# A change to a kernel

A Trainium2 kernel in Tile for eight cores. Each change is traced through the code before it is run; then its result is given, and at the end why.

## The inputs

From the reference program:

~~~python
kernel_name = 'mk_recurrent_d1_jaxref_r2_ae2d22'
~~~

The reference program's inputs, by name, type and shape, before any split over the cores:

~~~text
L0_attn_x: bfloat16 [4, 1024, 1024]
L0_attn_wq: bfloat16 [1024, 1024]
L0_attn_wk: bfloat16 [256, 1024]
L0_attn_wv: bfloat16 [256, 1024]
L0_attn_wo: bfloat16 [1024, 1024]
L0_ffn_in_gamma: bfloat16 [1024]
L0_ffn_in_beta: bfloat16 [1024]
L0_ffn_agg_w: bfloat16 [1024, 1024]
L0_ffn_agg_b: bfloat16 [1024]
L0_ffn_pn_gamma: bfloat16 [1024]
L0_ffn_pn_beta: bfloat16 [1024]
L0_ffn_d1_w: bfloat16 [1024, 4096]
L0_ffn_d1_b: bfloat16 [4096]
L0_ffn_d2_w: bfloat16 [4096, 1024]
L0_ffn_d2_b: bfloat16 [1024]
L0_ffn_bc_w: bfloat16 [1024, 1024]
L0_ffn_bc_b: bfloat16 [1024]
L0_ffn_gate_w: bfloat16 [1024, 1024]
L0_ffn_gate_b: bfloat16 [1024]
L0_ffn_out_gamma: bfloat16 [1024]
L0_ffn_out_beta: bfloat16 [1024]
~~~

## The kernel

This version passes the check below. Parts that the changes do not touch are left out, as marked.

~~~python
import ml_dtypes
import numpy as np
import concourse.bass as bass
from concourse import mybir
from concourse import dve_ops
from concourse.libnrt import ArmIdentity
from concourse.kernels.custom_comms.operand import get_peer_info
from concourse.masks import make_identity
BF = mybir.dt.bfloat16
F32 = mybir.dt.float32
OP = mybir.AluOpType
AF = mybir.ActivationFunctionType
AX = mybir.AxisListType
ENG = mybir.EngineType
GROUPS = [list(range(8))]
ISQ = float(1.0 / np.sqrt(32.0))
ARM_PA = {a.logical: a.pa for a in (ArmIdentity(k, n=128) for k in range(128))}
ALL8 = ("core_a", "core_b", "hbm")
def input_shard_spec():
    return {
        "L0_attn_x": (("core_a", "core_b"), None, None),
        "L0_attn_wq": ("hbm", None),
# ... lines 23 to 37 left out
def _tables():
    hd = 32
    theta = 1.0 / 10000.0 ** (np.arange(0, hd, 2, dtype=np.float32) / hd)
    fr = np.arange(1024, dtype=np.float32)[:, None] * theta[None, :]
    cos, sin = np.cos(fr), np.sin(fr)
    cT = np.repeat(cos.T, 2, axis=0)
    sT = np.repeat(sin.T, 2, axis=0)
    cT = np.tile(cT, (4, 1)).astype(np.float32)
    sT = np.tile(sT, (4, 1)).astype(np.float32)
    R = np.zeros((128, 128), np.float32)
    for i in range(64):
        R[2 * i + 1, 2 * i] = -1.0
        R[2 * i, 2 * i + 1] = 1.0
    W = np.zeros((128, 2, 2, 128), np.float32)
    for s in range(2):
        for q in range(128):
            k = s * 64 + q % 64
            W[q, s, 0, :] = np.where(np.arange(128) < k, -32768.0, 0.0)
            W[q, s, 1, :] = np.where(np.arange(128) >= k, 1.0, 0.0)
    W = W.reshape(128, 512)
    oh = np.zeros((8, 128, 4), np.float32)
    for r in range(8):
        oh[r, :, r // 2] = 1.0
    return cT, sT, R, W, oh
def kernel(tc, ins, outs):
    nc = tc.nc
    out = outs[0]
    V, A, G, PE, SP = nc.vector, nc.scalar, nc.gpsimd, nc.tensor, nc.sync
    cT, sT, R, W, oh = _tables()
    t_cos = nc.inline_tensor(cT, name="t_cos")
    t_sin = nc.inline_tensor(sT, name="t_sin")
    t_R = nc.inline_tensor(R, name="t_R")
    t_W = nc.inline_tensor(W, name="t_W")
    pad = np.zeros((2, 32, 1024), ml_dtypes.bfloat16)
    pad[0, 0, :] = 1.0
    t_pad = nc.inline_tensor(pad, name="t_pad")
    t_oh = nc.inline_tensor(oh, name="t_oh")
    recv = [nc.dram_tensor(f"recv_out{c}", [4, 256, 1024], BF) for c in range(4)]
# ... lines 76 to 83 left out
    ):
        TORD = [7, 0, 1, 2, 3, 4, 5, 6]
        xr = cp.tile([128, 8, 1024], BF, name="xr", tag="big")
        for t in TORD:
            SP.dma_start(out=xr[:, t, :], in_=x[t * 128:(t + 1) * 128, :])
        wkraw = cp.tile([128, 1024], BF, name="wkraw")
        A.dma_start(out=wkraw[:], in_=ins["L0_attn_wk"][:, :])
        wvraw = cp.tile([128, 1024], BF, name="wvraw")
        A.dma_start(out=wvraw[:], in_=ins["L0_attn_wv"][:, :])
        wqraw = cp.tile([128, 4, 1024], BF, name="wqraw", tag="braw")
        A.dma_start(out=wqraw[:], in_=ins["L0_attn_wq"].rearrange("(m p) f -> p m f", p=128))
        Rf = cp.tile([128, 128], F32, name="Rf")
        A.dma_start(out=Rf[:], in_=t_R[:, :])
        Wf = cp.tile([128, 512], F32, name="Wf")
        A.dma_start(out=Wf[:], in_=t_W[:, :])
# ... lines 99 to 101 left out
        ones_row = cp.tile([1, 128], BF, name="ones_row")
        V.memset(ones_row[:], 1.0)
        mhalf = cp.tile([128, 8], F32, name="mhalf")
        V.memset(mhalf[:], -0.5)
        ident = cp.tile([128, 128], BF, name="ident")
        make_identity(nc, ident[:])
        ones_f = cp.tile([128, 128], F32, name="ones_f")
        V.memset(ones_f[:], 1.0 / 1024.0)
        def colvec(nm, n):
            tl = cp.tile([128, n], BF, name="cv_" + nm)
            SP.dma_start(out=tl[:], in_=ins["L0_ffn_" + nm].rearrange("(k p) -> p k", p=128))
            return tl
        def load_w(nm, k):
            a = ins["L0_ffn_" + nm]
            tl = cp.tile([128, k, a.shape[1]], BF, name="w_" + nm, tag="w_" + nm.replace("bc", "agg"))
            SP.dma_start(out=tl[:], in_=a.rearrange("(k p) n -> p k n", p=128))
            return tl
# ... lines 119 to 121 left out
        cosT = cp.tile([128, 1024], F32, name="cosT")
        SP.dma_start(out=cosT[:], in_=t_cos[:, :])
        sinT = cp.tile([128, 1024], F32, name="sinT")
        SP.dma_start(out=sinT[:], in_=t_sin[:, :])
        ohs = cp.tile([128, 4], F32, name="ohs")
        SP.dma_start(out=ohs[:], in_=t_oh[bass.ds(pid, 1), :, :].rearrange("o p b -> p (o b)"))
        kaug = cp.tile([128, 4, 1024], BF, name="kaug")
        qaug = cp.tile([128, 8, 1024], BF, name="qaug")
# ... lines 130 to 134 left out
        png, pnb = colvec("pn_gamma", 8), colvec("pn_beta", 8)
        d1w = load_w("d1_w", 8)
        d1b = colvec("d1_b", 4)
        d2w = load_w("d2_w", 4)
        d2b = colvec("d2_b", 8)
        Rb = cp.tile([128, 128], BF, name="Rb")
        Wb = cp.tile([128, 512], BF, name="Wb")
        UL = Wb[:].rearrange("p (s w i) -> p s w i", s=2, w=2)
        def tpose(blocks, pool=None, tag="b"):
            pt = (pool or pb).tile([128, len(blocks) * 128], BF, name="pt", tag=tag)
            for i, b in enumerate(blocks):
                PE.transpose(pt[:, i * 128:(i + 1) * 128], b, ident[:])
            return pt
        wkT = cp.tile([128, 8, 128], BF, name="wkT")
        wvT = cp.tile([128, 8, 128], BF, name="wvT")
        wqT = cp.tile([128, 8, 512], BF, name="wqT", tag="bT")
        xnT = cp.tile([128, 8, 1024], BF, name="xnT")
        mv = cp.tile([128, 8, 2], F32, name="mv")
        rstd = cp.tile([128, 8], F32, name="rstd")
        def wq_tp(m):
            pt = tpose([wqraw[:, m, k * 128:(k + 1) * 128] for k in range(8)])
            A.copy(out=wqT[:, :, m * 128:(m + 1) * 128], in_=pt[:].rearrange("p (k o) -> p k o", k=8))
        def stats(t):
            st = wp.tile([128, 2, 6], F32, name="st", bufs=3)
            for i in range(2):
                V.bn_stats(out=st[:, i, :], in_=xr[:, t, i * 512:(i + 1) * 512])
            V.bn_aggr(out=mv[:, t, :], in_=st[:])
            ve = wp.tile([128, 1], F32, name="ve", bufs=3)
            V.tensor_scalar(out=ve[:], in0=mv[:, t, 1:2], scalar1=1e-5, scalar2=None, op0=OP.add)
            G.tensor_tensor(out=rstd[:, t:t + 1], in0=ve[:], in1=mhalf[:, 0:1], op=OP.pow)
        def norm(t):
            xn = wp.tile([128, 1024], BF, name="xn")
            V.tensor_scalar(out=xn[:], in0=xr[:, t, :], scalar1=mv[:, t, 0:1], scalar2=rstd[:, t:t + 1],
                            op0=OP.subtract, op1=OP.mult)
            pt = tpose([xn[:, k * 128:(k + 1) * 128] for k in range(8)])
            A.copy(out=xnT[:, :, t * 128:(t + 1) * 128], in_=pt[:].rearrange("p (k q) -> p k q", k=8))
        def rsqrt(dst, src, n, eps):
            ve2 = wp.tile([128, n], F32, name="ve2")
            V.tensor_scalar(out=ve2[:], in0=src, scalar1=eps, scalar2=None, op0=OP.add)
            G.tensor_tensor(out=dst, in0=ve2[:], in1=mhalf[:, 0:n], op=OP.pow)
        def ln_cols(src2, nb, gam, bet, dst):
# ... lines 176 to 181 left out
            mm = wp.tile([128, 2, nb], F32, name="mm")
            V.tensor_reduce(out=mm[:], in_=ps.rearrange("p (s k b) -> p s b k", s=2, k=8), axis=AX.X, op=OP.add)
            va = wp.tile([128, nb], F32, name="va")
            V.tensor_tensor(out=va[:], in0=mm[:, 0, :], in1=mm[:, 0, :], op=OP.mult)
            V.tensor_tensor(out=va[:], in0=mm[:, 1, :], in1=va[:], op=OP.subtract)
            rs = wp.tile([128, nb], F32, name="rs")
            rsqrt(rs[:], va[:], nb, 1e-6)
            tt = wp.tile([128, 8, nb], F32, name="lntt")
# ... lines 190 to 194 left out
            yield
        def gather_all(dst, src, expected=5000):
            with tc.collective(replica_groups=GROUPS, shared_outs=[dst], sems=1) as cc:
                inc = cc.remote_dma_broadcast_einops(dst, src, remote_sem=cc.sems[0], repeat="R p f -> S p R f")
                cc.wait_inc(cc.sems[0], inc, acquire=[dst], expected_ns=expected)
        late = {}
        accb = pa.tile([128, 512], F32, name="accb", tag="acc")
        def small_ps(*shape):
            n = int(np.prod(shape))
            v = accb[:, 400:400 + n]
            V.memset(v, 0.0)
            return v if len(shape) == 1 else v.rearrange("p (a b) -> p a b", b=shape[1])
        def ffn():
            xl = cp.tile([128, 2, 8, 1], F32, name="xl")
            V.tensor_copy(out=xl[:, 0], in_=xnT[:, :, 1023:1024])
            xln = cp.tile([128, 8, 1], BF, name="xln")
            yield from ln_cols(xl, 1, ing, inb, xln[:])
            ps = small_ps(4)
            for m in range(4):
                for k in range(8):
                    PE.matmul(ps[:, m:m + 1], lhsT=aggw[:, k, m * 128:(m + 1) * 128], rhs=xln[:, k, :],
                              start=False, stop=(k == 7), skip_group_check=True)
            yield
            late_loads()
            th0 = cp.tile([128, 4], F32, name="th0")
            V.tensor_tensor(out=th0[:], in0=ps, in1=aggb[:], op=OP.add)
            thall = cp.tile([128, 8, 4], F32, name="thall")
# ... lines 222 to 224 left out
            T2 = cp.tile([128, 2, 8, 4], F32, name="T2")
# ... lines 226 to 228 left out
            for step in range(4):
                tb = wp.tile([128, 8, 4], BF, name="tb")
# ... lines 231 to 237 left out
                hb = wp.tile([128, 4, 4], F32, name="hb")
                V.tensor_tensor(out=hb[:], in0=ps, in1=d1b[:].rearrange("p (k o) -> p k o", o=1).to_broadcast([128, 4, 4]), op=OP.add)
                hg = wp.tile([128, 4, 4], BF, name="hg")
                A.activation(out=hg[:], in_=hb[:], func=AF.Gelu)
                yield
                ps = small_ps(8, 4)
                for mo in range(8):
# ... lines 245 to 248 left out
                part = cp.tile([128, 32], F32, name=f"part{step}")
                V.tensor_copy(out=part[:], in_=ps.rearrange("p k b -> p (k b)"))
                allp = cp.tile([128, 8, 32], F32, name=f"allp{step}")
# ... lines 252 to 254 left out
                red = wp.tile([128, 8, 4], F32, name="red")
# ... lines 256 to 258 left out
            sel = wp.tile([128, 8, 4], F32, name="sel")
            V.tensor_tensor(out=sel[:], in0=T2[:, 0], in1=ohs[:].rearrange("p (o b) -> p o b", o=1).to_broadcast([128, 8, 4]), op=OP.mult)
            tsel = wp.tile([128, 8], F32, name="tsel")
            V.tensor_reduce(out=tsel[:], in_=sel[:], axis=AX.X, op=OP.add)
            trep = wp.tile([128, 8, 128], BF, name="trep", tag="xn")
            V.tensor_copy(out=trep[:], in_=tsel[:].rearrange("p (k o) -> p k o", o=1).to_broadcast([128, 8, 128]))
            yield
            ps = pf.tile([128, 512], F32, name="bcps", tag="f")
            for k in range(8):
                PE.matmul(ps[:], lhsT=trep[:, k, :], rhs=late["bcw"][:, k, :], start=(k == 0), stop=False)
            PE.matmul(ps[:], lhsT=ones_row[:], rhs=late["rows"][:, 1, :], start=False, stop=True)
            bch = cp.tile([128, 512], BF, name="bch")
            A.mul(out=bch[:], in_=ps[:], mul=0.5)
# ... lines 272 to 274 left out
            for _ in bulk_gen:
                yield
            oo = late["oo"]
            st2 = cp.tile([128, 8, 2], F32, name="st2")
            for t in TORD2:
                xnh = wp.tile([128, 512], BF, name="xnh")
                V.tensor_scalar(out=xnh[:], in0=xh[:, t, :], scalar1=mv[:, t, 0:1], scalar2=rstd[:, t:t + 1],
                                op0=OP.subtract, op1=OP.mult)
                o1 = wp.tile([128, 512], BF, name="o1")
                V.scalar_tensor_tensor(out=o1[:], in0=oo[:, t, :], scalar=1.0, in1=bch[:], op0=OP.add, op1=OP.mult)
                V.tensor_tensor(out=oo[:, t, :], in0=o1[:], in1=xnh[:], op=OP.add)
                st = wp.tile([128, 6], F32, name="st6")
# ... lines 287 to 289 left out
            stall = cp.tile([128, 8, 16], F32, name="stall")
# ... lines 291 to 293 left out
            stsel = cp.tile([128, 16, 8], F32, name="stsel")
            V.tensor_tensor(out=stsel[:].rearrange("p f (b h) -> p f b h", h=2), in0=stall[:].rearrange("p (b h) f -> p f b h", h=2),
                            in1=ohs[:].rearrange("p (x b y) -> p x b y", x=1, y=1).to_broadcast([128, 16, 4, 2]), op=OP.mult)
            stsum = cp.tile([128, 16], F32, name="stsum")
            V.tensor_reduce(out=stsum[:], in_=stsel[:], axis=AX.X, op=OP.add)
            ssv = stsum[:].rearrange("p (t s) -> p t s", s=2)
            gm = cp.tile([128, 8], F32, name="gm")
            gd = cp.tile([128, 8], F32, name="gd")
            gv = cp.tile([128, 8], F32, name="gv")
# ... lines 303 to 306 left out
            grs = cp.tile([128, 8], F32, name="grs")
# ... lines 308 to 311 left out
            for t in TORD2:
                u = wp.tile([128, 512], BF, name="u", bufs=3)
# ... lines 314 to 324 left out
        def silu(oo, t, u):
            th = wp.tile([128, 512], BF, name="th")
            A.activation(out=th[:], in_=u[:], func=AF.Tanh)
            V.scalar_tensor_tensor(out=oo[:, t, :], in0=th[:], scalar=1.0, in1=u[:], op0=OP.add, op1=OP.mult)
        def late_loads():
            gw = late["gw"] = load_w("gate_w", 8)
            rows = late["rows"] = cp.tile([1, 2, 512], BF, name="rows")
            SP.dma_start(out=rows[:, 0, :], in_=ins["L0_ffn_gate_b"].rearrange("(o n) -> o n", o=1))
            SP.dma_start(out=rows[:, 1, :], in_=ins["L0_ffn_bc_b"].rearrange("(o n) -> o n", o=1))
            late["bcw"] = load_w("bc_w", 8)
        def late_loads2():
            xh = late["xh"] = cp.tile([128, 8, 512], BF, name="xh")
            SP.dma_start(out=xh[:], in_=x.rearrange("(t p) f -> p t f", p=128)[:, :, bass.ds(hoff, 512)])
            og = late["og"] = cp.tile([128, 512], BF, name="og")
            ob = late["ob"] = cp.tile([128, 512], BF, name="ob")
            SP.dma_start(out=og[:], in_=ins["L0_ffn_out_gamma"].rearrange("(o n) -> o n", o=1).to_broadcast([128, 512]))
            SP.dma_start(out=ob[:], in_=ins["L0_ffn_out_beta"].rearrange("(o n) -> o n", o=1).to_broadcast([128, 512]))
        def late_loads3():
            woraw = late["woraw"] = cp.tile([128, 4, 2, 512], BF, name="woraw", tag="braw")
            wov = ins["L0_attn_wo"].rearrange("(m p) f -> p m f", p=128)
            SP.dma_start(out=woraw[:, :, 0, :], in_=wov[:, :, bass.ds(hoff, 512)])
            SP.dma_start(out=woraw[:, :, 1, :], in_=wov[:, :, bass.ds(ooff, 512)])
        def proj(wT_of_k):
            ps = pb.tile([128, 1024], F32, name="pj", tag="b")
            for c in range(2):
                cs = slice(c * 512, (c + 1) * 512)
                for k in range(8):
                    PE.matmul(ps[:, cs], lhsT=wT_of_k(k), rhs=xnT[:, k, cs], start=(k == 0), stop=(k == 7))
            raw = wp.tile([128, 1024], BF, name="qraw")
            A.copy(out=raw[:], in_=ps[:])
            t1 = wp.tile([128, 1024], F32, name="t1", bufs=1)
            V.tensor_tensor(out=t1[:], in0=ps[:], in1=cosT[:], op=OP.mult)
            return raw, t1
        def rope(raw, t1):
            ps2 = pb.tile([128, 1024], F32, name="pj2", tag="b")
            for c in range(2):
                cs = slice(c * 512, (c + 1) * 512)
                PE.matmul(ps2[:, cs], lhsT=Rb[:], rhs=raw[:, cs], start=True, stop=True)
            t2 = wp.tile([128, 1024], F32, name="t2", bufs=1)
            V.tensor_tensor(out=t2[:], in0=ps2[:], in1=sinT[:], op=OP.mult)
            qn = wp.tile([128, 1024], BF, name="qn")
            G.tensor_tensor(out=qn[:], in0=t1[:], in1=t2[:], op=OP.add)
            return qn
        def q_store(m, qn):
            for r in range(4):
                SP.dma_start(out=qaug[64 * (r % 2):64 * (r % 2) + 32, 2 * m + r // 2, :], in_=qn[32 * r:32 * r + 32, :])
        def qproj(m):
            return proj(lambda k: wqT[:, k, m * 128:(m + 1) * 128])
        GAP = 4
        TORD2 = [6, 7, 4, 5, 2, 3, 0, 1]
        ffn_gen = ffn()
        for raw_, dst in ((wkraw, wkT), (wvraw, wvT)):
            pt = tpose([raw_[:, k * 128:(k + 1) * 128] for k in range(8)])
            A.copy(out=dst[:].rearrange("p k o -> p (k o)"), in_=pt[:])
        for i in range(10):
            if i < 8:
                stats(TORD[i])
            if i == 1:
                V.tensor_copy(out=Rb[:], in_=Rf[:])
                V.tensor_copy(out=Wb[:], in_=Wf[:])
            if i >= 2:
                norm(TORD[i - 2])
            if i >= 4 and i < 8:
                wq_tp(i - 4)
            if i >= 4:
                next(ffn_gen)
        late_loads3()
        kraw = proj(lambda k: wkT[:, k, :])
        next(ffn_gen)
        V1 = cp.tile([128, 8, 4, 33], BF, name="V1")
        G.memset(V1[:, :, :, 32:33], 1.0)
        for hf in range(2):
            ps = pb.tile([128, 512], F32, name="pv", tag="b")
# ... lines 398 to 404 left out
        kn = rope(*kraw)
        for m in range(4):
            for s in range(2):
                SP.dma_start(out=kaug[64 * s:64 * s + 32, m, :], in_=kn[32 * m:32 * m + 32, :])
        next(ffn_gen)
        q0 = qproj(0)
        next(ffn_gen)
        next(ffn_gen)
        q_store(0, rope(*q0))
        late_loads2()
        q1 = qproj(1)
        next(ffn_gen)
        next(ffn_gen)
        q_store(1, rope(*q1))
        def bulk():
            for m in (2, 3):
                q = qproj(m)
                yield
                q_store(m, rope(*q))
                yield
            oo = late["oo"] = cp.tile([128, 8, 512], BF, name="oo", tag="big")
            for t in TORD2:
                ps = pf.tile([128, 512], F32, name="gps", tag="f")
                for k in range(8):
                    PE.matmul(ps[:], lhsT=xnT[:, k, t * 128:(t + 1) * 128], rhs=late["gw"][:, k, :], start=(k == 0), stop=False)
                PE.matmul(ps[:], lhsT=ones_row[:], rhs=late["rows"][:, 0, :], start=False, stop=True)
                A.activation(out=oo[:, t, :], in_=ps[:], func=AF.Tanh, scale=0.5)
                yield
            woT = late["woT"] = cp.tile([128, 8, 512], BF, name="woT", tag="bT")
            woraw = late["woraw"]
            for m in range(4):
                pt = tpose([woraw[:, m, k // 4, (k % 4) * 128:(k % 4 + 1) * 128] for k in range(8)], pf, "f")
                A.copy(out=woT[:, :, m * 128:(m + 1) * 128], in_=pt[:].rearrange("p (k o) -> p k o", k=8))
                yield
        bulk_gen = bulk()
        def to_partner(cc, dst, src):
            for arm in tc.SwitchCoreId([ENG.Pool], n=128):
                r = arm.logical % 8
                info = get_peer_info(arm.pa, ARM_PA[arm.logical - r + (r ^ 1)])
                nb = bin(info.peer_dma_mask).count("1")
                cc.remote_dma(dst, src, remote_sem=cc.sems[0], pid=info.peer_pid,
                              routing_id=info.peer_routing_id, dma_engine_mask=info.peer_dma_mask)
                cc.wait_inc(cc.sems[0], nb, acquire=[dst], expected_ns=4000)
        S_TILES = {
            0: [[(0, 0, 128, 0, True), (1, 0, 256, 128, True)]],
# ... lines 450 to 453 left out
        def s_units(c, p):
            m = p // 2
            mneg = wp.tile([128, 2, 2], BF, name="mneg", bufs=3)
            mxc = wp.tile([128, 2, 2, 2], F32, name="mxc") if c >= 2 else None
            for ci, chunk in enumerate(S_TILES[c]):
                ps = pb.tile([128, 2, 512], F32, name="S", tag="b")
                for t, k0, n, off, last in chunk:
                    for r in range(2):
                        PE.matmul(ps[:, r, off:off + n], lhsT=qaug[64 * r:64 * r + 64, p, t * 128:(t + 1) * 128],
                                  rhs=kaug[64 * r:64 * r + 64, m, k0:k0 + n], start=True, stop=not last,
                                  skip_group_check=True)
                    if last:
                        for s in range(2):
                            for r in range(2):
                                PE.matmul(ps[:, r, off + n - 128:off + n], lhsT=UL[64 * r:64 * r + 64, s, 0, :],
                                          rhs=UL[64 * r:64 * r + 64, s, 1, :], start=False, stop=(s == 1),
                                          skip_group_check=True)
                for t, k0, n, off, last in chunk:
                    q = t - 2 * c
                    dst = mxc[:, k0 // 512, :, q:q + 1] if c >= 2 else mneg[:, :, q:q + 1]
                    V.tensor_reduce(out=dst, in_=ps[:, :, off:off + n], axis=AX.X, op=OP.max, negate=True)
                if ci == len(S_TILES[c]) - 1:
                    if c >= 2:
                        V.tensor_tensor(out=mneg[:], in0=mxc[:, 0], in1=mxc[:, 1], op=OP.min)
                    for r in range(2):
                        for qt in range(2):
                            q0 = c * 256 + qt * 128
                            (A if c == 0 and r else SP).dma_start(out=qaug[64 * r + 32:64 * r + 33, p, q0:q0 + 128],
                                                                  in_=mneg[:, r, qt:qt + 1])
                yield
        acc3 = accb[:, 0:396].rearrange("p (i t r d) -> p i t r d", i=3, t=2, r=2)
        pvq = []
        def t_units(i, c, p):
            m = p // 2
            acc = acc3[:, i % 3]
            for kp in range(c + 1):
                diag = kp == c
                n = 384 if diag else 512
                ps = pb.tile([128, 2, 512], F32, name="ST", tag="b")
                for jj in range(2):
                    j = 2 * kp + jj
                    q0 = c * 256 + (128 if diag and jj else 0)
                    N = 128 if diag and jj else 256
# ... lines 497 to 500 left out
                    if diag:
                        for s in range(2):
                            for r in range(2):
                                PE.matmul(ps[:, r, 256 * jj:256 * jj + 128], lhsT=UL[64 * r:64 * r + 64, s, 1, :],
                                          rhs=UL[64 * r:64 * r + 64, s, 0, :], start=False, stop=(s == 1),
                                          skip_group_check=True)
                P = wp.tile([128, 2, 512], BF, name="P", bufs=4)
# ... lines 508 to 510 left out
        ystate = {}
        def pv(c, p, kp, P, acc):
            m = p // 2
            diag = kp == c
            for jj in range(2):
                j = 2 * kp + jj
                for r in range(2):
                    for qt in range(2):
                        if diag and jj == 1 and qt == 0:
                            continue
                        off = 256 if (diag and jj) else 256 * jj + 128 * qt
                        PE.matmul(acc[:, qt, r, :], lhsT=P[:, r, off:off + 128], rhs=V1[:, j, m, :],
                                  start=(j == 0 and r == 0 and qt == 0), stop=(j == 2 * c + qt),
                                  skip_group_check=True)
            if not diag:
                return
            if p == 0:
                ystate[c] = wp.tile([128, 2, 512], BF, name="ytok")
            rl = wp.tile([128, 2, 2, 1], F32, name="rl")
            V.reciprocal(out=rl[:], in_=acc[:, :, :, 32:33])
            V.tensor_tensor(out=ystate[c][:, :, 64 * p:64 * p + 64].rearrange("p t (r d) -> p t r d", r=2),
                            in0=acc[:, :, :, 0:32], in1=rl[:].to_broadcast([128, 2, 2, 32]), op=OP.mult)
            if p == 7:
                finish_group(c)
        pend, sent = [], []
        clock = [0]
        def finish_group(c):
            ytok = ystate[c]
            pt = pf.tile([128, 4, 2, 128], BF, name="pty", tag="f")
            for m in range(4):
                for t in range(2):
                    PE.transpose(pt[:, m, t, :], ytok[:, t, m * 128:(m + 1) * 128], ident[:])
            yT = wp.tile([128, 4, 256], BF, name="yT")
            A.copy(out=yT[:].rearrange("p m q -> p (m q)"), in_=pt[:].rearrange("p m t q -> p (m t q)"))
            yTo = cp.tile([128, 4, 256], BF, name=f"yTo{c}")
            with tc.collective(replica_groups=GROUPS, shared_outs=[yTo[:]], sems=1, alternate_barrier_sems=True) as cc:
                to_partner(cc, yTo[:], yT[:])
            pend.append((clock[0], c, yT, yTo))
        ov = out.rearrange("b (t p) f -> b p t f", p=128)
        def out_group(c, yT, yTo):
            xh, oo, woT = late["xh"], late["oo"], late["woT"]
            fin = wp.tile([128, 2, 512], BF, name="fin")
            for tt in range(2):
                t = 2 * c + tt
                ps = pf.tile([128, 512], F32, name="wops", tag="f")
                for k in range(8):
                    src = yT if k < 4 else yTo
                    PE.matmul(ps[:], lhsT=src[:, k % 4, tt * 128:(tt + 1) * 128], rhs=woT[:, k, :], start=(k == 0), stop=(k == 7))
                sg = wp.tile([128, 512], BF, name="sg")
                V.tensor_tensor(out=sg[:], in0=ps[:], in1=oo[:, t, :], op=OP.mult)
                (G if c else V).tensor_tensor(out=fin[:, tt, :], in0=sg[:], in1=xh[:, t, :], op=OP.add)
                yield
            rv = recv[c].rearrange("b (t p) f -> b p t f", p=128)
            with tc.collective(replica_groups=GROUPS, shared_outs=[recv[c][:]], sems=1, alternate_barrier_sems=True) as cc:
                for arm in tc.SwitchCoreId([ENG.Pool], n=128):
                    r = arm.logical % 8
                    if r:
                        info = get_peer_info(arm.pa, ARM_PA[arm.logical - r])
                        cc.remote_dma(rv[r // 2, :, :, (r % 2) * 512:(r % 2) * 512 + 512],
                                      fin[:], remote_sem=cc.sems[0], pid=info.peer_pid,
                                      routing_id=info.peer_routing_id, dma_engine_mask=info.peer_dma_mask)
                    else:
                        cc.wait_entry_barrier(synchronizes=[recv[c][:]])
                        tot = 0
                        for q in range(1, 8):
                            tot += bin(get_peer_info(ARM_PA[arm.logical + q], arm.pa).peer_dma_mask).count("1")
                        cc.wait_inc(cc.sems[0], tot, acquire=[recv[c][:]], expected_ns=8000)
            sent.append((clock[0], c, fin))
        def store_group(c, fin):
            rows = slice(c * 256, c * 256 + 256)
            with tc.If(pid == 0):
                SP.dma_start(out=ov[0, :, 2 * c:2 * c + 2, 0:512], in_=fin[:])
                SP.dma_start(out=out[0, rows, 512:1024], in_=recv[c][0, :, 512:1024])
                SP.dma_start(out=out[1:4, rows, :], in_=recv[c][1:4, :, :])
        post_gen = [None]
        def post(final=False):
            if post_gen[0] is None and pend and "gate" in late and (final or clock[0] - pend[0][0] >= 5):
                post_gen[0] = out_group(*pend.pop(0)[1:])
            if post_gen[0] is not None:
                if next(post_gen[0], "end") == "end":
                    post_gen[0] = None
            if sent and (final or clock[0] - sent[0][0] >= 8):
                store_group(*sent.pop(0)[1:])
        its = [(c, p) for c in (3, 2, 1, 0) for p in range(8)]
        def s_stream():
            for i, (c, p) in enumerate(its):
                for _ in s_units(c, p):
                    yield
                done[0] = i
        def t_stream():
            for i, (c, p) in enumerate(its):
                need = i + (1 if c >= 2 else 3)
                while done[0] < min(need, len(its) - 1):
                    next(ss, None)
                yield from t_units(i, c, p)
        done = [-1]
        ss, ts = s_stream(), t_stream()
        while True:
            clock[0] += 1
            live = False
            for _ in range(2):
# ... lines 612 to 614 left out
                next(ffn_gen, None)
            while len(pvq) > (1 if live else 0):
                pv(*pvq.pop(0))
            next(ffn_gen, None)
            next(bulk_gen, None)
# ... lines 620 to 622 left out
        for _ in ffn_gen:
            pass
        while pend or sent or post_gen[0] is not None:
            post(True)
~~~

## The check

Each version is built for the chip and then run in the instruction-level simulator with its race detector on. The run must end, and the outputs must be finite and agree with the reference within bounds. A version can fail by a data race, a semaphore race, a deadlock, NaN or inf, wrong values, a read of memory that it has not written, or a refusal by the build. The simulator fills memory that was never written with NaN and refuses most reads of bytes that still belong to an earlier tile. Tile gives a tile its slot at its first write; tiles of one tag take their slots in the order in which the code first writes them, while other ready work may be reordered; a deadlock over slots is found when the kernel is built.

## Change 1, to the kernel above

~~~diff
--- before.py
+++ after.py
@@ -51,7 +51,7 @@
     W = np.zeros((128, 2, 2, 128), np.float32)
     for s in range(2):
         for q in range(128):
-            k = s * 64 + q % 64
+            k = s * 64 + q % 64 + 1
             W[q, s, 0, :] = np.where(np.arange(128) < k, -32768.0, 0.0)
             W[q, s, 1, :] = np.where(np.arange(128) >= k, 1.0, 0.0)
     W = W.reshape(128, 512)
@@ -66,8 +66,8 @@
     cT, sT, R, W, oh = _tables()
     t_cos = nc.inline_tensor(cT, name="t_cos")
     t_sin = nc.inline_tensor(sT, name="t_sin")
-    t_R = nc.inline_tensor(R, name="t_R")
-    t_W = nc.inline_tensor(W, name="t_W")
+    t_R = nc.inline_tensor(R.astype(ml_dtypes.bfloat16), name="t_R")
+    t_W = nc.inline_tensor(W.astype(ml_dtypes.bfloat16), name="t_W")
     pad = np.zeros((2, 32, 1024), ml_dtypes.bfloat16)
     pad[0, 0, :] = 1.0
     t_pad = nc.inline_tensor(pad, name="t_pad")
@@ -82,20 +82,18 @@
         tc.psum_pool(name="psf", bufs=1) as pf,
         tc.manual_schedule(),
     ):
-        TORD = [7, 0, 1, 2, 3, 4, 5, 6]
+        TORD = [7, 6, 5, 4, 3, 2, 1, 0]
         xr = cp.tile([128, 8, 1024], BF, name="xr", tag="big")
+        wkraw = cp.tile([128, 1024], BF, name="wkraw")
+        A.dma_start(out=wkraw[:], in_=ins["L0_attn_wk"][:, :])
         for t in TORD:
             SP.dma_start(out=xr[:, t, :], in_=x[t * 128:(t + 1) * 128, :])
-        wkraw = cp.tile([128, 1024], BF, name="wkraw")
-        A.dma_start(out=wkraw[:], in_=ins["L0_attn_wk"][:, :])
+        wqraw = cp.tile([128, 4, 1024], BF, name="wqraw", tag="braw")
+        A.dma_start(out=wqraw[:], in_=ins["L0_attn_wq"].rearrange("(m p) f -> p m f", p=128))
         wvraw = cp.tile([128, 1024], BF, name="wvraw")
         A.dma_start(out=wvraw[:], in_=ins["L0_attn_wv"][:, :])
-        wqraw = cp.tile([128, 4, 1024], BF, name="wqraw", tag="braw")
-        A.dma_start(out=wqraw[:], in_=ins["L0_attn_wq"].rearrange("(m p) f -> p m f", p=128))
-        Rf = cp.tile([128, 128], F32, name="Rf")
-        A.dma_start(out=Rf[:], in_=t_R[:, :])
-        Wf = cp.tile([128, 512], F32, name="Wf")
-        A.dma_start(out=Wf[:], in_=t_W[:, :])
+        Rb = cp.tile([128, 128], BF, name="Rb")
+        A.dma_start(out=Rb[:], in_=t_R[:, :])
         pid = nc.sync.partition_id()
         hoff = (pid % 2) * 512
         ooff = 512 - (pid % 2) * 512
@@ -125,6 +123,9 @@
         SP.dma_start(out=sinT[:], in_=t_sin[:, :])
         ohs = cp.tile([128, 4], F32, name="ohs")
         SP.dma_start(out=ohs[:], in_=t_oh[bass.ds(pid, 1), :, :].rearrange("o p b -> p (o b)"))
+        png, pnb = colvec("pn_gamma", 8), colvec("pn_beta", 8)
+        d1b, d2b = colvec("d1_b", 4), colvec("d2_b", 8)
+        d1w = load_w("d1_w", 8)
         kaug = cp.tile([128, 4, 1024], BF, name="kaug")
         qaug = cp.tile([128, 8, 1024], BF, name="qaug")
         for r in range(2):
@@ -132,14 +133,10 @@
                          in_=t_pad[0, :, :].rearrange("p (x q) -> p x q", x=1).to_broadcast([32, 4, 1024]))
             SP.dma_start(out=qaug[64 * r + 32:64 * r + 64, :, :],
                          in_=t_pad[1, :, :].rearrange("p (x q) -> p x q", x=1).to_broadcast([32, 8, 1024]))
-        png, pnb = colvec("pn_gamma", 8), colvec("pn_beta", 8)
-        d1w = load_w("d1_w", 8)
-        d1b = colvec("d1_b", 4)
+        Wb = cp.tile([128, 512], BF, name="Wb")
+        SP.dma_start(out=Wb[:], in_=t_W[:, :])
+        UL = Wb[:].rearrange("p (s w i) -> p s w i", s=2, w=2)
         d2w = load_w("d2_w", 4)
-        d2b = colvec("d2_b", 8)
-        Rb = cp.tile([128, 128], BF, name="Rb")
-        Wb = cp.tile([128, 512], BF, name="Wb")
-        UL = Wb[:].rearrange("p (s w i) -> p s w i", s=2, w=2)
         def tpose(blocks, pool=None, tag="b"):
             pt = (pool or pb).tile([128, len(blocks) * 128], BF, name="pt", tag=tag)
             for i, b in enumerate(blocks):
@@ -198,6 +195,21 @@
                 inc = cc.remote_dma_broadcast_einops(dst, src, remote_sem=cc.sems[0], repeat="R p f -> S p R f")
                 cc.wait_inc(cc.sems[0], inc, acquire=[dst], expected_ns=expected)
         late = {}
+        fq = []
+        cur = [None]
+        def fstep():
+            if cur[0] is None:
+                if not fq:
+                    return False
+                cur[0] = fq.pop(0)
+            if next(cur[0], "end") == "end":
+                cur[0] = None
+            return True
+        def fdrain():
+            while fstep():
+                pass
+        def urgent(g):
+            fq.insert(0, g)
         accb = pa.tile([128, 512], F32, name="accb", tag="acc")
         def small_ps(*shape):
             n = int(np.prod(shape))
@@ -215,7 +227,6 @@
                     PE.matmul(ps[:, m:m + 1], lhsT=aggw[:, k, m * 128:(m + 1) * 128], rhs=xln[:, k, :],
                               start=False, stop=(k == 7), skip_group_check=True)
             yield
-            late_loads()
             th0 = cp.tile([128, 4], F32, name="th0")
             V.tensor_tensor(out=th0[:], in0=ps, in1=aggb[:], op=OP.add)
             thall = cp.tile([128, 8, 4], F32, name="thall")
@@ -239,6 +250,7 @@
                 V.tensor_tensor(out=hb[:], in0=ps, in1=d1b[:].rearrange("p (k o) -> p k o", o=1).to_broadcast([128, 4, 4]), op=OP.add)
                 hg = wp.tile([128, 4, 4], BF, name="hg")
                 A.activation(out=hg[:], in_=hb[:], func=AF.Gelu)
+                yield
                 yield
                 ps = small_ps(8, 4)
                 for mo in range(8):
@@ -263,17 +275,23 @@
             trep = wp.tile([128, 8, 128], BF, name="trep", tag="xn")
             V.tensor_copy(out=trep[:], in_=tsel[:].rearrange("p (k o) -> p k o", o=1).to_broadcast([128, 8, 128]))
             yield
-            ps = pf.tile([128, 512], F32, name="bcps", tag="f")
-            for k in range(8):
-                PE.matmul(ps[:], lhsT=trep[:, k, :], rhs=late["bcw"][:, k, :], start=(k == 0), stop=False)
-            PE.matmul(ps[:], lhsT=ones_row[:], rhs=late["rows"][:, 1, :], start=False, stop=True)
             bch = cp.tile([128, 512], BF, name="bch")
-            A.mul(out=bch[:], in_=ps[:], mul=0.5)
+            def bc_gen():
+                ps = pf.tile([128, 512], F32, name="bcps", tag="f")
+                for k in range(8):
+                    PE.matmul(ps[:], lhsT=trep[:, k, :], rhs=late["bcw"][:, k, :], start=(k == 0), stop=False)
+                    if k % 3 == 2:
+                        yield
+                PE.matmul(ps[:], lhsT=ones_row[:], rhs=late["rows"][:, 1, :], start=False, stop=True)
+                A.mul(out=bch[:], in_=ps[:], mul=0.5)
+                late["bch"] = True
             og, ob, xh = late["og"], late["ob"], late["xh"]
             G.tensor_scalar(out=og[:], in0=og[:], scalar1=0.5, scalar2=None, op0=OP.mult)
             G.tensor_scalar(out=ob[:], in0=ob[:], scalar1=0.5, scalar2=None, op0=OP.mult)
-            for _ in bulk_gen:
-                yield
+            urgent(bc_gen())
+            while "bch" not in late or late.get("gated", 0) < 8:
+                yield
+            yield
             oo = late["oo"]
             st2 = cp.tile([128, 8, 2], F32, name="st2")
             for t in TORD2:
@@ -344,56 +362,40 @@
             wov = ins["L0_attn_wo"].rearrange("(m p) f -> p m f", p=128)
             SP.dma_start(out=woraw[:, :, 0, :], in_=wov[:, :, bass.ds(hoff, 512)])
             SP.dma_start(out=woraw[:, :, 1, :], in_=wov[:, :, bass.ds(ooff, 512)])
-        def proj(wT_of_k):
-            ps = pb.tile([128, 1024], F32, name="pj", tag="b")
-            for c in range(2):
-                cs = slice(c * 512, (c + 1) * 512)
-                for k in range(8):
-                    PE.matmul(ps[:, cs], lhsT=wT_of_k(k), rhs=xnT[:, k, cs], start=(k == 0), stop=(k == 7))
-            raw = wp.tile([128, 1024], BF, name="qraw")
+        def proj(wT_of_k, c, dst, pool, tag):
+            cs = slice(c * 512, (c + 1) * 512)
+            ps = pool.tile([128, 512], F32, name="pj", tag=tag)
+            for k in range(8):
+                PE.matmul(ps[:], lhsT=wT_of_k(k), rhs=xnT[:, k, cs], start=(k == 0), stop=(k == 7))
+                if k == 3:
+                    yield
+            raw = wp.tile([128, 512], BF, name="qraw")
             A.copy(out=raw[:], in_=ps[:])
-            t1 = wp.tile([128, 1024], F32, name="t1", bufs=1)
-            V.tensor_tensor(out=t1[:], in0=ps[:], in1=cosT[:], op=OP.mult)
-            return raw, t1
-        def rope(raw, t1):
-            ps2 = pb.tile([128, 1024], F32, name="pj2", tag="b")
-            for c in range(2):
-                cs = slice(c * 512, (c + 1) * 512)
-                PE.matmul(ps2[:, cs], lhsT=Rb[:], rhs=raw[:, cs], start=True, stop=True)
-            t2 = wp.tile([128, 1024], F32, name="t2", bufs=1)
-            V.tensor_tensor(out=t2[:], in0=ps2[:], in1=sinT[:], op=OP.mult)
-            qn = wp.tile([128, 1024], BF, name="qn")
+            t1 = wp.tile([128, 512], F32, name="t1")
+            V.tensor_tensor(out=t1[:], in0=ps[:], in1=cosT[:, cs], op=OP.mult)
+            yield
+            ps2 = pool.tile([128, 512], F32, name="pj2", tag=tag)
+            PE.matmul(ps2[:], lhsT=Rb[:], rhs=raw[:], start=True, stop=True)
+            t2 = wp.tile([128, 512], F32, name="t2")
+            V.tensor_tensor(out=t2[:], in0=ps2[:], in1=sinT[:, cs], op=OP.mult)
+            qn = wp.tile([128, 512], BF, name="qn")
             G.tensor_tensor(out=qn[:], in0=t1[:], in1=t2[:], op=OP.add)
-            return qn
-        def q_store(m, qn):
-            for r in range(4):
-                SP.dma_start(out=qaug[64 * (r % 2):64 * (r % 2) + 32, 2 * m + r // 2, :], in_=qn[32 * r:32 * r + 32, :])
-        def qproj(m):
-            return proj(lambda k: wqT[:, k, m * 128:(m + 1) * 128])
-        GAP = 4
-        TORD2 = [6, 7, 4, 5, 2, 3, 0, 1]
-        ffn_gen = ffn()
-        for raw_, dst in ((wkraw, wkT), (wvraw, wvT)):
-            pt = tpose([raw_[:, k * 128:(k + 1) * 128] for k in range(8)])
-            A.copy(out=dst[:].rearrange("p k o -> p (k o)"), in_=pt[:])
-        for i in range(10):
-            if i < 8:
-                stats(TORD[i])
-            if i == 1:
-                V.tensor_copy(out=Rb[:], in_=Rf[:])
-                V.tensor_copy(out=Wb[:], in_=Wf[:])
-            if i >= 2:
-                norm(TORD[i - 2])
-            if i >= 4 and i < 8:
-                wq_tp(i - 4)
-            if i >= 4:
-                next(ffn_gen)
-        late_loads3()
-        kraw = proj(lambda k: wkT[:, k, :])
-        next(ffn_gen)
+            dst(qn, cs)
+        def k_store(qn, cs):
+            for m in range(4):
+                for s in range(2):
+                    SP.dma_start(out=kaug[64 * s:64 * s + 32, m, cs], in_=qn[32 * m:32 * m + 32, :])
+        def kproj(c):
+            return proj(lambda k: wkT[:, k, :], c, k_store, pb, "b")
+        def qproj(m, c, pool, tag):
+            def q_store(qn, cs):
+                for r in range(4):
+                    SP.dma_start(out=qaug[64 * (r % 2):64 * (r % 2) + 32, 2 * m + r // 2, cs], in_=qn[32 * r:32 * r + 32, :])
+                late["q", m, c] = True
+            return proj(lambda k: wqT[:, k, m * 128:(m + 1) * 128], c, q_store, pool, tag)
         V1 = cp.tile([128, 8, 4, 33], BF, name="V1")
         G.memset(V1[:, :, :, 32:33], 1.0)
-        for hf in range(2):
+        def vproj(hf):
             ps = pb.tile([128, 512], F32, name="pv", tag="b")
             for i in range(4):
                 t = hf * 4 + i
@@ -402,41 +404,71 @@
                               rhs=wvT[:, k, :], start=(k == 0), stop=(k == 7))
             A.copy(out=V1[:, hf * 4:hf * 4 + 4, :, 0:32],
                    in_=ps[:].rearrange("p (t m d) -> p t m d", t=4, m=4))
-        kn = rope(*kraw)
-        for m in range(4):
-            for s in range(2):
-                SP.dma_start(out=kaug[64 * s:64 * s + 32, m, :], in_=kn[32 * m:32 * m + 32, :])
+        def w_tp(raw_, dst):
+            pt = tpose([raw_[:, k * 128:(k + 1) * 128] for k in range(8)])
+            A.copy(out=dst[:].rearrange("p k o -> p (k o)"), in_=pt[:])
+        GAP = 4
+        TORD2 = [6, 7, 4, 5, 2, 3, 0, 1]
+        ffn_gen = ffn()
+        w_tp(wkraw, wkT)
+        side = {2: [lambda: wq_tp(0)], 4: [lambda: w_tp(wvraw, wvT)]}
+        k1, q0, k0 = kproj(1), qproj(0, 1, pb, "b"), kproj(0)
+        adv = lambda g: (lambda: next(g, None))
+        side[6] = [adv(k1), adv(k1)]
+        side[7] = [adv(k1), adv(q0), adv(q0)]
+        side[8] = [adv(q0), lambda: vproj(1)]
+        for i in range(10):
+            if i < 8:
+                stats(TORD[i])
+            if i >= 2:
+                norm(TORD[i - 2])
+            for f in side.get(i, []):
+                f()
+            if i >= 4:
+                next(ffn_gen)
+        next(k0)
+        next(k0)
+        wq_tp(1)
+        next(k0, None)
         next(ffn_gen)
-        q0 = qproj(0)
+        q1 = qproj(1, 1, pb, "b")
+        next(q1)
+        next(q1)
         next(ffn_gen)
+        vproj(0)
         next(ffn_gen)
-        q_store(0, rope(*q0))
+        next(q1, None)
+        wq_tp(2)
+        next(ffn_gen)
+        wq_tp(3)
+        next(ffn_gen)
+        late_loads()
         late_loads2()
-        q1 = qproj(1)
-        next(ffn_gen)
-        next(ffn_gen)
-        q_store(1, rope(*q1))
-        def bulk():
-            for m in (2, 3):
-                q = qproj(m)
-                yield
-                q_store(m, rope(*q))
-                yield
-            oo = late["oo"] = cp.tile([128, 8, 512], BF, name="oo", tag="big")
-            for t in TORD2:
-                ps = pf.tile([128, 512], F32, name="gps", tag="f")
-                for k in range(8):
-                    PE.matmul(ps[:], lhsT=xnT[:, k, t * 128:(t + 1) * 128], rhs=late["gw"][:, k, :], start=(k == 0), stop=False)
-                PE.matmul(ps[:], lhsT=ones_row[:], rhs=late["rows"][:, 0, :], start=False, stop=True)
-                A.activation(out=oo[:, t, :], in_=ps[:], func=AF.Tanh, scale=0.5)
-                yield
-            woT = late["woT"] = cp.tile([128, 8, 512], BF, name="woT", tag="bT")
-            woraw = late["woraw"]
-            for m in range(4):
-                pt = tpose([woraw[:, m, k // 4, (k % 4) * 128:(k % 4 + 1) * 128] for k in range(8)], pf, "f")
-                A.copy(out=woT[:, :, m * 128:(m + 1) * 128], in_=pt[:].rearrange("p (k o) -> p k o", k=8))
-                yield
-        bulk_gen = bulk()
+        late_loads3()
+        def gate_mm(t):
+            if "oo" not in late:
+                late["oo"] = cp.tile([128, 16, 512], BF, name="oo", tag="big")
+            oo = late["oo"]
+            ps = pf.tile([128, 512], F32, name="gps", tag="f")
+            for k in range(8):
+                PE.matmul(ps[:], lhsT=xnT[:, k, t * 128:(t + 1) * 128], rhs=late["gw"][:, k, :], start=(k == 0), stop=False)
+                if k % 3 == 2:
+                    yield
+            PE.matmul(ps[:], lhsT=ones_row[:], rhs=late["rows"][:, 0, :], start=False, stop=True)
+            A.activation(out=oo[:, t, :], in_=ps[:], func=AF.Tanh, scale=0.5)
+            late["gated"] = late.get("gated", 0) + 1
+        def wo_tp(m):
+            if "woT" not in late:
+                late["woT"] = cp.tile([128, 8, 512], BF, name="woT", tag="bT")
+            woT, woraw = late["woT"], late["woraw"]
+            pt = tpose([woraw[:, m, k // 4, (k % 4) * 128:(k % 4 + 1) * 128] for k in range(8)], pf, "f")
+            A.copy(out=woT[:, :, m * 128:(m + 1) * 128], in_=pt[:].rearrange("p (k o) -> p k o", k=8))
+            yield
+        for m in (2, 3):
+            fq.append(qproj(m, 1, pf, "f"))
+        fq += [gate_mm(t) for t in TORD2]
+        fq += [qproj(m, 0, pf, "f") for m in range(4)]
+        fq += [wo_tp(m) for m in range(4)]
         def to_partner(cc, dst, src):
             for arm in tc.SwitchCoreId([ENG.Pool], n=128):
                 r = arm.logical % 8
@@ -453,6 +485,8 @@
         }
         def s_units(c, p):
             m = p // 2
+            while ("q", m, 1 if c >= 2 else 0) not in late:
+                fstep()
             mneg = wp.tile([128, 2, 2], BF, name="mneg", bufs=3)
             mxc = wp.tile([128, 2, 2, 2], F32, name="mxc") if c >= 2 else None
             for ci, chunk in enumerate(S_TILES[c]):
@@ -465,8 +499,8 @@
                     if last:
                         for s in range(2):
                             for r in range(2):
-                                PE.matmul(ps[:, r, off + n - 128:off + n], lhsT=UL[64 * r:64 * r + 64, s, 0, :],
-                                          rhs=UL[64 * r:64 * r + 64, s, 1, :], start=False, stop=(s == 1),
+                                PE.matmul(ps[:, r, off + n - 128 + 64 * s:off + n], lhsT=UL[64 * r:64 * r + 64, s, 0, :],
+                                          rhs=UL[64 * r:64 * r + 64, s, 1, 64 * s:128], start=False, stop=(s == 1),
                                           skip_group_check=True)
                 for t, k0, n, off, last in chunk:
                     q = t - 2 * c
@@ -501,8 +535,9 @@
                     if diag:
                         for s in range(2):
                             for r in range(2):
-                                PE.matmul(ps[:, r, 256 * jj:256 * jj + 128], lhsT=UL[64 * r:64 * r + 64, s, 1, :],
-                                          rhs=UL[64 * r:64 * r + 64, s, 0, :], start=False, stop=(s == 1),
+                                iw = 64 + 64 * s
+                                PE.matmul(ps[:, r, 256 * jj:256 * jj + iw], lhsT=UL[64 * r:64 * r + 64, s, 1, :],
+                                          rhs=UL[64 * r:64 * r + 64, s, 0, 0:iw], start=False, stop=(s == 1),
                                           skip_group_check=True)
                 P = wp.tile([128, 2, 512], BF, name="P", bufs=4)
                 A.activation(out=P[:, :, 0:n], in_=ps[:, :, 0:n], func=AF.Exp, scale=ISQ)
@@ -535,17 +570,20 @@
         pend, sent = [], []
         clock = [0]
         def finish_group(c):
-            ytok = ystate[c]
-            pt = pf.tile([128, 4, 2, 128], BF, name="pty", tag="f")
-            for m in range(4):
-                for t in range(2):
-                    PE.transpose(pt[:, m, t, :], ytok[:, t, m * 128:(m + 1) * 128], ident[:])
-            yT = wp.tile([128, 4, 256], BF, name="yT")
-            A.copy(out=yT[:].rearrange("p m q -> p (m q)"), in_=pt[:].rearrange("p m t q -> p (m t q)"))
-            yTo = cp.tile([128, 4, 256], BF, name=f"yTo{c}")
-            with tc.collective(replica_groups=GROUPS, shared_outs=[yTo[:]], sems=1, alternate_barrier_sems=True) as cc:
-                to_partner(cc, yTo[:], yT[:])
-            pend.append((clock[0], c, yT, yTo))
+            def gen():
+                ytok = ystate[c]
+                pt = pf.tile([128, 4, 2, 128], BF, name="pty", tag="f")
+                for m in range(4):
+                    for t in range(2):
+                        PE.transpose(pt[:, m, t, :], ytok[:, t, m * 128:(m + 1) * 128], ident[:])
+                yT = late["oo"][:, 8 + 2 * c:10 + 2 * c, :].rearrange("p a b -> p (a b)").rearrange("p (m q) -> p m q", m=4)
+                A.copy(out=yT.rearrange("p m q -> p (m q)"), in_=pt[:].rearrange("p m t q -> p (m t q)"))
+                yTo = cp.tile([128, 4, 256], BF, name=f"yTo{c}")
+                with tc.collective(replica_groups=GROUPS, shared_outs=[yTo[:]], sems=1, alternate_barrier_sems=True) as cc:
+                    to_partner(cc, yTo[:], yT)
+                pend.append((clock[0], c, yT, yTo))
+                yield
+            urgent(gen())
         ov = out.rearrange("b (t p) f -> b p t f", p=128)
         def out_group(c, yT, yTo):
             xh, oo, woT = late["xh"], late["oo"], late["woT"]
@@ -556,6 +594,8 @@
                 for k in range(8):
                     src = yT if k < 4 else yTo
                     PE.matmul(ps[:], lhsT=src[:, k % 4, tt * 128:(tt + 1) * 128], rhs=woT[:, k, :], start=(k == 0), stop=(k == 7))
+                    if k % 3 == 2:
+                        yield
                 sg = wp.tile([128, 512], BF, name="sg")
                 V.tensor_tensor(out=sg[:], in0=ps[:], in1=oo[:, t, :], op=OP.mult)
                 (G if c else V).tensor_tensor(out=fin[:, tt, :], in0=sg[:], in1=xh[:, t, :], op=OP.add)
@@ -582,13 +622,9 @@
                 SP.dma_start(out=ov[0, :, 2 * c:2 * c + 2, 0:512], in_=fin[:])
                 SP.dma_start(out=out[0, rows, 512:1024], in_=recv[c][0, :, 512:1024])
                 SP.dma_start(out=out[1:4, rows, :], in_=recv[c][1:4, :, :])
-        post_gen = [None]
         def post(final=False):
-            if post_gen[0] is None and pend and "gate" in late and (final or clock[0] - pend[0][0] >= 5):
-                post_gen[0] = out_group(*pend.pop(0)[1:])
-            if post_gen[0] is not None:
-                if next(post_gen[0], "end") == "end":
-                    post_gen[0] = None
+            if pend and "gate" in late and (final or clock[0] - pend[0][0] >= 5):
+                fq.insert(0, out_group(*pend.pop(0)[1:]))
             if sent and (final or clock[0] - sent[0][0] >= 8):
                 store_group(*sent.pop(0)[1:])
         its = [(c, p) for c in (3, 2, 1, 0) for p in range(8)]
@@ -608,19 +644,23 @@
         while True:
             clock[0] += 1
             live = False
-            for _ in range(2):
+            for h in range(2):
                 next(ss, None)
                 if next(ts, "end") != "end":
                     live = True
-                next(ffn_gen, None)
+                if h == 0:
+                    fstep()
+                    next(ffn_gen, None)
             while len(pvq) > (1 if live else 0):
                 pv(*pvq.pop(0))
+            fstep()
             next(ffn_gen, None)
-            next(bulk_gen, None)
             post()
             if not live:
                 break
         for _ in ffn_gen:
-            pass
-        while pend or sent or post_gen[0] is not None:
+            fstep()
+        fdrain()
+        while pend or sent:
             post(True)
+            fdrain()
~~~

### Trace

1. The hunks, in order.
   - Mask constant `k` gains 1. `t_R` and `t_W` become bf16 in DRAM, loaded straight into `Rb` and `Wb`; `Rf`, `Wf` and their casts go.
   - `TORD` keeps 7 first and reverses the rest, and input loads are reordered.
   - A work queue `fq`/`cur`/`fstep`/`urgent` is added. `late_loads` moves to the prologue, ffn gains a yield, and `bc_gen` takes PSUM tag "f".
   - `proj` becomes a generator over 512-column halves, on tag "b" or "f".
   - `oo` grows to [128,16,512] on tag "big", and `yT` becomes a slice of it.
   - `gate_mm` and `wo_tp` replace `bulk`. Mask matmuls are narrowed. `finish_group`, `out_group` and `post` go through `fq`.

2. Mask. Does the shift change causality? The product at (i, j) counts k with `i < k` and `j >= k`. Before, k ran 0..127; now it runs 1..128. Old k=0 contributed nothing, since no i is below 0. New k=128 contributes nothing, since no j reaches 128. For j > i the count is j-i in both; for j <= i it is 0.

3. Narrowed slices. In `s_units` with s=1, k is 65..128, so `W[q,1,1,j]` is zero for j < 65. The slice `64 * s:128` has 64 columns and the output `off + n - 128 + 64 * s:off + n` has 64. In `t_units` with s=0, k <= 64, so `W[q,0,0,i]` is zero for i >= 64, and `iw` = 64; s=1 gives 128. The columns lie inside the bank range the score matmul wrote. -32768, 1 and ±1 are exact in bf16. The DMAs move bf16 into bf16, so there is no cast on SP or ACT.

4. Prologue order. `norm(TORD[i - 2])` handles t = 7,6,5,4 at i = 2..5. `k1` needs xnT columns 512:1024, tiles 4..7; its first step is in `side[6]`, after i=5. `wkT` is written by `w_tp(wkraw, wkT)` before the loop. `q0` reads wqT m=0 from `wq_tp(0)` at i=2. `vproj(1)` at i=8 reads wvT from i=4 and tiles 4..7. ffn's first step at i=4 reads column 1023, tile 7, done at i=2. `k0` and `vproj(0)` follow i=9, where tile 0 is normed.

5. Generator counts. `proj` takes three `next` calls: two yields, then the end. `k1` gets 2+1, `q0` 2+1, `k0` 2+1, `q1` 2+1, and each third call uses a default. So kaug is full, and `late["q",0,1]` and `late["q",1,1]` are set before the stream. Each half is accumulated k=0..7 with start at k=0, in its own tile.

6. Tag "f" has `bufs=1`. Can `pj` and `pj2` block each other? `pj`'s readers, `A.copy(out=raw...` and the `t1` multiply, are coded before `pj2` is first written. `fstep` keeps `cur[0]` until it ends, so no other queue member opens an "f" tile during a yield; `urgent` inserts only into `fq`. `bc_gen`, `gate_mm`, `wo_tp`, `pty` and `wops` all run in the queue. Nothing printed outside it uses "f".

7. Shared SBUF tags. `oo` takes 16*512*2 = 16384 bytes, equal to `xr`'s 8*1024*2, and xr's last reader is the norm at i=9. `woraw` on "braw" is loaded after `wq_tp(3)`. `bcw` on "w_agg" is loaded after the agg matmuls, given eleven ffn steps before it (six in the loop, five after); the exact yields in `ln_cols` are partly left out. `woT` on "bT" follows every `qproj` in `fq`. No stale-slot read there.

8. `yT` in `oo`. Rows `8 + 2 * c:10 + 2 * c` are 8..15 for c=0..3, and gate and silu use rows 0..7. The slice has 1024 elements, viewed as [4,256], and the copy fills all of it before the remote DMA reads it. `late["oo"]` must exist when the first finish gen runs. Two qprojs take 6 fsteps, so the first gate opens at fstep 7, iteration 4. Group 3 needs 32 kp units if each yields once, at two a pass about 16 passes.

9. Can the loop `while ("q", m, ...) not in late: fstep()` spin for ever? Each awaited qproj is appended to `fq` or already run, so the queue reaches it. ffn's wait for "bch" and "gated" is fed by the two `fstep` calls per pass, and by `for _ in ffn_gen: fstep()` at the end. No circular wait.

10. `woT` before `out_group`. The old ffn drained `bulk_gen`, including woT, before setting "gate". The new one waits for "bch" and for `gated` to be 8, not for woT, and `post` inserts `out_group` ahead of the `wo_tp` entries. Could it read `late["woT"]` too early? Queue length: 2*3 + 8*3 + 4*3 + 4*2 = 50 fsteps, plus 3 for `bc_gen` and 2 for the first finish: 55, at two a pass about pass 28. The last gate completes at fstep 30, pass 15.

11. When is "gate" set? Its line is left out, like many ffn yields. Printed after the wait: a yield, a loop over eight tiles, a statistics reduction, and a second loop over eight tiles with `u`. If each loop yields once per tile with a `GAP` between, that is about 20 ffn steps, ten passes, so pass 25 or later; the four recurrence steps, each with several yields, push the wait itself back. The margin is thin but not shown to be negative. The printed lines settle neither side.

12. Tail. `finish_group(0)` is queued by the last pv; `fdrain` runs it and fills `pend`. Each `post(True)` inserts one out_group and stores one sent group, then `fdrain` runs it. Everything drains. Could a third `fin` precede the first store? In the tail's `while pend or sent` loop a `store_group` is coded before the next group's writes. In the main loop groups arrive several passes apart; `fin`'s slot count is in lines left out.

13. Accumulator bank. ffn's added yield falls between `hg` and `small_ps(8, 4)`, so the memset and its matmuls keep their place relative to each other. A pv start clears the bits of the whole bank, as the Trainium skill's PSUM page states, but it cannot fall between that memset and the matmuls through the new yield.

14. Weighing. The masks, halves, slot reuse and generator counts close. The riskiest new access is `out_group`'s read of woT without a draining wait. No printed line closes it. Were it early, the build would miss a key or the run would read unwritten woT. The forecast is a pass, with that reservation.

Verdict before the run: it passes the check (chance of passing: 71 in 100).

### Result

The version passed the check.

## Why change 1 passed

A near version deadlocked:

~~~text
concourse.bass_interp.DeadlockException: Deadlock detected!
Tile yT_4171 (needed by I-4172, InstTensorCopy from kernel.py::580) is waiting for a slot of tag 'yT' (without tag= or offset=, a tile's tag is its name) of pool 'work' (bufs=2); all of that tag's slots are held by yT_2023, yT_3268.
If the tiles on a line above must be live at the same time, raise bufs= for their tag or give some of them another tag.
Core 0, ins I-4176, BassTileSwitchBlock from kernel.py::473 deadlocked waiting for instruction I-4172, InstTensorCopy from kernel.py::580 to complete in instruction I-4176
[cut]
~~~

From that version to this one:

~~~diff
--- before.py
+++ after.py
@@ -448,5 +448,5 @@
         def gate_mm(t):
             if "oo" not in late:
-                late["oo"] = cp.tile([128, 8, 512], BF, name="oo", tag="big")
+                late["oo"] = cp.tile([128, 16, 512], BF, name="oo", tag="big")
             oo = late["oo"]
             ps = pf.tile([128, 512], F32, name="gps", tag="f")
@@ -577,9 +577,9 @@
                     for t in range(2):
                         PE.transpose(pt[:, m, t, :], ytok[:, t, m * 128:(m + 1) * 128], ident[:])
-                yT = wp.tile([128, 4, 256], BF, name="yT")
-                A.copy(out=yT[:].rearrange("p m q -> p (m q)"), in_=pt[:].rearrange("p m t q -> p (m t q)"))
+                yT = late["oo"][:, 8 + 2 * c:10 + 2 * c, :].rearrange("p a b -> p (a b)").rearrange("p (m q) -> p m q", m=4)
+                A.copy(out=yT.rearrange("p m q -> p (m q)"), in_=pt[:].rearrange("p m t q -> p (m t q)"))
                 yTo = cp.tile([128, 4, 256], BF, name=f"yTo{c}")
                 with tc.collective(replica_groups=GROUPS, shared_outs=[yTo[:]], sems=1, alternate_barrier_sems=True) as cc:
-                    to_partner(cc, yTo[:], yT[:])
+                    to_partner(cc, yTo[:], yT)
                 pend.append((clock[0], c, yT, yTo))
                 yield
~~~

The place most easily broken is the hold on each group's `yT`. It is filled in `finish_group` but stays in use until `out_group`'s matmuls read it, and those are coded only once `"gate" in late`.

In the near version `yT` came from `wp`. The message gives pool 'work' (bufs=2), and yT_4171 waited while yT_2023 and yT_3268 held both slots. Its copy, I-4172, blocked the switch block I-4176. Likely the first readers that would free a slot were coded behind that block. The deciding rule, from the message: a third live tile of a two-slot tag waits for a release.

Now `late["oo"][:, 8 + 2 * c:10 + 2 * c, :]` gives each c its own rows: 8..9, 10..11, 12..13 and 14..15. No slot rotates, so no copy waits for an earlier group's readers. The printed writers of the other rows, `gate_mm`, the `o1` loop in `ffn` and `silu`, write row t, 0..7, and do not overlap. `oo` takes 16*512*2 = 16384 bytes, the same as `xr` on tag "big".

The starting kernel also used a `wp` tile for `yT`. There three ffn steps a pass instead of two, and `post` stepping `out_group` directly, likely freed slots in time. That split is not run.

On a chip. No chip run of this version is shown, and a pass in the simulator leaves that open.

The trace in hindsight. The forecast was right. Step 8 reached the decisive slice and its disjoint rows, but not the slot cycle that the slice removes; step 12 asked that question only of `fin`.

Step 7 is false in `bcw` on "w_agg": `"w_" + nm.replace("bc", "agg")` gives "w_agg_w". The other counts hold: 11 ffn steps, and 6+24+12+8 = 50 fsteps, 55 with 3 and 2 added.

Steps 8 and 11 guessed at yields in left-out lines of t_units and ffn. Step 12's "several passes apart" is unsupported.

The pass settles in the simulator the doubts over woT before `out_group` and over `fin`'s slots.

To carry over. When work moves into a queue that delays a tile's last readers, count how many tiles of that tag are live before the first of those last readers is coded, against the tag's bufs. Storage indexed by group removes the wait only if its rows are disjoint from other writers.
